# A change to a kernel

A Trainium2 kernel in Tile for eight cores. Each change is traced through the code before it is run; then its result is given, and at the end why.

## The reference

~~~python
import numpy as np
import jax
import jax.numpy as jnp
def _softmax(x, axis=-1):
    return jax.nn.softmax(x, axis=axis)
def _gelu(x):
    return jax.nn.gelu(x, approximate=True)
def _silu(x):
    return jax.nn.silu(x)
def _sigmoid(x):
    return jax.nn.sigmoid(x)
def _layernorm(x, axis=-1, eps=1e-05):
    m = jnp.mean(x, axis=axis, keepdims=True)
    v = jnp.var(x, axis=axis, keepdims=True)
    return (x - m) / jnp.sqrt(v + eps)
def _scatter_add(tgt, idx, src, axis=0):
    return tgt.at[idx].add(src)
def _segment_sum(src, seg, n):
    return jax.ops.segment_sum(src, seg, n)
kernel_name = 'mk_adj_preln_d1_adj_r2_9347f2'
def setup_float32(seed: int=0):
    np.random.seed(seed)
    _w = jnp.asarray
    def _rec_inputs():
        import jax
        import jax.numpy as jnp
        _gk = jax.random.key(0)
        x = 7.22e-05 + 1 * jax.random.normal(jax.random.fold_in(_gk, 1), (32, 256, 512), jnp.float32)
        _a = jax.random.bernoulli(jax.random.fold_in(_gk, 2), 0.0078125, (32, 256, 256))
        _a = jnp.logical_or(_a, jnp.swapaxes(_a, -1, -2))
        _a = jnp.logical_or(_a, jnp.eye(256, dtype=bool))
        _af = _a.astype(jnp.float32)
        _af = _af * jax.random.uniform(jax.random.fold_in(_gk, 3), (32, 256, 256), jnp.float32, 0.05, 4.42607)
        adj = _af
        return (x, adj)
    x, adj = _rec_inputs()
    def _L0_gnn_setup():
        import jax, jax.numpy as jnp
        import numpy as np
        NUM_HEADS = 16
        key = jax.random.key(0)
        ks = jax.random.split(key, 7)
        B, N, D = (16, 256, 512)
        return {'x': jax.random.normal(ks[0], (B, N, D), dtype=jnp.float32), 'spatial_encoding': jax.random.normal(ks[1], (B, N, N), dtype=jnp.float32), 'edge_encoding': jax.random.normal(ks[2], (B, N, N), dtype=jnp.float32), 'Wq': jax.random.normal(ks[3], (D, D), dtype=jnp.float32) * D ** (-0.5), 'Wk': jax.random.normal(ks[4], (D, D), dtype=jnp.float32) * D ** (-0.5), 'Wv': jax.random.normal(ks[5], (D, D), dtype=jnp.float32) * D ** (-0.5), 'Wo': jax.random.normal(ks[6], (D, D), dtype=jnp.float32) * D ** (-0.5)}
    _L0_gnn_all = _L0_gnn_setup()
    _L0_gnn_in = {k: v for k, v in _L0_gnn_all.items() if k in ('Wq', 'Wk', 'Wv', 'Wo')}
    del _L0_gnn_all
    return {'x': x, 'adj': adj, 'L0_gnn_Wq': _L0_gnn_in['Wq'], 'L0_gnn_Wk': _L0_gnn_in['Wk'], 'L0_gnn_Wv': _L0_gnn_in['Wv'], 'L0_gnn_Wo': _L0_gnn_in['Wo']}
def reference_float32(x, adj, L0_gnn_Wq, L0_gnn_Wk, L0_gnn_Wv, L0_gnn_Wo):
    import jax
    import jax.numpy as jnp
    def _L0_gnn_ref(x, spatial_encoding, edge_encoding, Wq, Wk, Wv, Wo):
        import jax, jax.numpy as jnp
        import numpy as np
        NUM_HEADS = 16
        B, N, D = x.shape
        H = NUM_HEADS
        hd = D // H
        scale = D ** (-0.5)
        def split_heads(t):
            return t.reshape(B, N, H, hd).transpose(0, 2, 1, 3)
        q = split_heads(x @ Wq.T)
        k = split_heads(x @ Wk.T)
        v = split_heads(x @ Wv.T)
        bias = (spatial_encoding + edge_encoding)[:, None]
        a = jnp.einsum('bhnd,bhmd->bhnm', q, k) * scale + bias
        row_nonzero = jnp.any(a != 0, axis=-1, keepdims=True)
        a = jnp.where(row_nonzero, a, -jnp.inf)
        p = jax.nn.softmax(a, axis=-1)
        p = jnp.where(jnp.isnan(p), 0.0, p)
        o = jnp.einsum('bhnm,bhmd->bhnd', p, v)
        o = o.transpose(0, 2, 1, 3).reshape(B, N, D)
        return o @ Wo.T
    h = jnp.maximum(_layernorm(x, axis=-1), 0.0)
    x = x + _L0_gnn_ref(h, adj, adj, L0_gnn_Wq, L0_gnn_Wk, L0_gnn_Wv, L0_gnn_Wo)
    return x
_drawn_inputs = setup_float32
def setup_float32(seed=0):
    import zlib
    import numpy as np
    out = dict(_drawn_inputs(seed))
    spreads = {}
    factors = {'L0_gnn_Wq': 3.433, 'L0_gnn_Wk': 3.386}
    for name, (base, spread) in spreads.items():
        noise = np.random.default_rng([zlib.crc32(name.encode()), seed]).standard_normal(out[name].shape)
        drawn = base * np.exp(spread * noise) if base else spread * noise
        out[name] = jnp.asarray(drawn.astype(out[name].dtype))
    for name, factor in factors.items():
        out[name] = (out[name] * factor).astype(out[name].dtype)
    return out
def setup_inputs():
    return {k: jnp.asarray(v).astype(jnp.bfloat16) for k, v in setup_float32(0).items()}
def reference(**inputs):
    out = reference_float32(**{k: v.astype(jnp.float32) for k, v in inputs.items()})
    return jax.tree.map(lambda v: v.astype(jnp.bfloat16), out)
~~~

## The kernel

This version passes the check below.

~~~python
from concourse import bass, mybir
from concourse.masks import make_identity
from concourse.libnrt import (
    PhysicalAddress,
    get_dma_mask_from_physical,
    logical_to_physical_core_id,
)
A = mybir.ActivationFunctionType
ALU = mybir.AluOpType
ET = mybir.EngineType
BF = mybir.dt.bfloat16
F32 = mybir.dt.float32
NB = 4
D = 512
N = 256
H = 16
SCALE = 512.0 ** -0.5
EPS = 1e-5
R_LO, R_HI = 1e-30, 1e6
BIAS_LO, BIAS_HI = 1e-30, 900.0
FLAGS = 18
def input_shard_spec():
    return {}
def _to_rank0(arm):
    base = arm.logical - arm.logical % 8
    dst = logical_to_physical_core_id(base)
    pa = PhysicalAddress.from_phys(dst, node_id=arm.node_id_4)
    return pa, get_dma_mask_from_physical(arm.pa.phys, dst)
def _arrivals(arm):
    base = arm.logical - arm.logical % 8
    masks = [
        get_dma_mask_from_physical(logical_to_physical_core_id(base + q), arm.pa.phys)
        for q in range(1, 8)
    ]
    return sum(bin(m).count("1") for m in masks)
def kernel(tc, ins, outs):
    nc = tc.nc
    x, adj, out = ins["x"], ins["adj"], outs[0]
    wq, wk, wv, wo = (ins["L0_gnn_" + n] for n in ("Wq", "Wk", "Wv", "Wo"))
    outv = out.rearrange("(r b) (c p) d -> p r b c d", b=NB, p=128)
    with (
        tc.sbuf_pool(name="const", bufs=1) as cp,
        tc.sbuf_pool(name="work", bufs=2) as wp,
        tc.sbuf_pool(name="small", bufs=4) as sp,
        tc.psum_pool(name="ps_s", bufs=2) as ps_s,
        tc.psum_pool(name="ps_o", bufs=1) as ps_o,
        tc.psum_pool(name="ps_m", bufs=3) as ps_m,
    ):
        land = [cp.tile([128, 7, D + FLAGS * (i == 7)], BF, name=f"land{i}") for i in range(8)]
        xs = [cp.tile([128, 2, D], BF, name=f"x{b}") for b in range(NB)]
        ad = [cp.tile([128, 2, N], BF, name=f"adj{b}") for b in range(NB)]
        wraw = {n: cp.tile([128, m, D], BF, name="raw_" + n) for n, m in (("q", 2), ("k", 2))}
        vpart_raw = cp.tile([128, 2, 128], BF, name="vpart_raw")
        vpart = cp.tile([128, 2, 128], BF, name="vpart")
        wvT = cp.tile([128, 4, D], BF, name="wvT")
        part_raw = cp.tile([128, 4, 128], BF, name="part_raw")
        part = cp.tile([128, 4, 128], BF, name="part")
        parts = cp.tile([128, 8, 4, 128], BF, name="parts")
        def load_w(eng, n, t, lo=0, hi=4):
            eng.dma_start(
                out=wraw[n][:, lo:hi, :],
                in_=t[lo * 128:hi * 128, :].rearrange("(c p) d -> p c d", p=128),
            )
        def load_x(eng, b, r, lo=0, hi=2):
            eng.dma_start(
                out=xs[b][:, lo:hi, :],
                in_=x[r * NB + b, lo * 128:hi * 128, :].rearrange("(c p) d -> p c d", p=128),
            )
        def load_adj(eng, b, r):
            eng.dma_start(out=ad[b][:], in_=adj[r * NB + b].rearrange("(c p) d -> p c d", p=128))
        def load_block(dst, t, r):
            d, e = r // 2 * 128, r % 2 * 256
            nc.sync.dma_start(out=dst, in_=t[e:e + 256, d:d + 128].rearrange("(c p) d -> p c d", p=128))
        def load_part(r):
            load_block(vpart_raw[:], wv, r)
            g, t, d = 2 + r // 4, (wq, wk)[r // 2 % 2], r % 2 * 256
            nc.sync.dma_start(
                out=part_raw[:, 0:2, :].rearrange("p a b -> p (a b)"), in_=t[g * 128:(g + 1) * 128, d:d + 256]
            )
            load_block(part_raw[:, 2:4, :], wo, r)
        for arm in tc.SwitchCoreId([ET.SP, ET.Activation], n=128):
            r = arm.logical % 8
            load_x(nc.sync, 0, r, 0, 1)
            load_w(nc.scalar, "q", wq, 0, 1)
            load_x(nc.sync, 0, r, 1, 2)
            load_w(nc.scalar, "k", wk, 0, 1)
            load_part(r)
            load_w(nc.sync, "q", wq, 1, 2)
            load_w(nc.scalar, "k", wk, 1, 2)
            load_adj(nc.sync, 0, r)
            load_x(nc.sync, 1, r)
        warm = cp.tile([128, D], BF, name="warm")
        nc.vector.memset(warm[:], 0.0)
        ident = cp.tile([128, 128], BF, name="ident")
        make_identity(nc, ident[:])
        half = cp.tile([128, 2, 1], F32, name="half")
        nc.gpsimd.memset(half[:], -0.5)
        nc.gpsimd.memset(land[7][:, :, D:], 1.0)
        ones = cp.tile([128, 1], BF, name="ones")
        nc.gpsimd.memset(ones[:], 1.0)
        vs = [cp.tile([128, 2, H, 33], BF, name=f"v{b}") for b in range(2)]
        for t in vs:
            nc.gpsimd.memset(t[:, :, :, 32:33], 1.0)
        wqkT = [cp.tile([128, 2, 4, 128], BF, name=f"wqkT{g}") for g in range(2)]
        def qk_weight(g, i, d):
            if g < 2:
                return wqkT[g][:, i, d, :]
            return parts[:, (g - 2) * 4 + i * 2 + d // 2, d % 2, :]
        def wo_weight(g, lo=0, hi=2):
            return parts[:, 2 * g + lo:2 * g + hi, 2:4, :].rearrange("p r a b -> p r (a b)")
        def evac(eng, dst, src):
            if eng is nc.scalar:
                eng.activation(dst, src, A.Copy)
            else:
                eng.tensor_copy(dst, src)
        def transpose_rows(dst, n, g):
            for d in range(4):
                nc.tensor.transpose(dst[:, d, :], wraw[n][:, g, d * 128:(d + 1) * 128], ident[:])
        def transpose_qk_pe(g, pool, tag):
            pt = pool.tile([128, 2, 4, 128], BF, name="pt_w", tag=tag)
            for i, n in enumerate("qk"):
                transpose_rows(pt[:, i], n, g)
            return pt
        def transpose_qk(g, eng):
            evac(eng, wqkT[g][:], transpose_qk_pe(g, ps_m, "m")[:])
        def row_stats(src, mv):
            st = sp.tile([128, 6], F32, name="st")
            nc.vector.bn_stats(st[:], src)
            nc.vector.bn_aggr(mv, st[:])
        mvs = {}
        def rsqrt(mv, n):
            rstd = sp.tile([128, n, 1], F32, name="rstd")
            nc.vector.tensor_scalar(out=rstd[:], in0=mv[:, :, 1:2], scalar1=EPS, scalar2=None, op0=ALU.add)
            nc.gpsimd.tensor_tensor(out=rstd[:], in0=rstd[:], in1=half[:, 0:n], op=ALU.pow)
            return rstd
        def layernorm_stats(b, c):
            if c == 0:
                mvs[b] = sp.tile([128, 2, 2], F32, name="mv")
            row_stats(xs[b][:, c, :], mvs[b][:, c, :])
        def layernorm(b):
            xh = wp.tile([128, 2, D], BF, name="xh")
            layernorm_stats(b, 1)
            mv = mvs[b]
            rstd = rsqrt(mv, 2)
            shift = sp.tile([128, 2, 1], F32, name="shift")
            nc.gpsimd.tensor_tensor(out=shift[:], in0=mv[:, :, 0:1], in1=rstd[:], op=ALU.mult)
            nc.gpsimd.tensor_scalar(out=shift[:], in0=shift[:], scalar1=-1.0, scalar2=None, op0=ALU.mult)
            for c in range(2):
                nc.gpsimd.tensor_scalar(
                    out=xh[:, c, :], in0=xs[b][:, c, :], scalar1=rstd[:, c, :], scalar2=shift[:, c, :],
                    op0=ALU.mult, op1=ALU.add,
                )
            return xh
        def first_layernorm():
            mvs, rstds, xhs = [], [], []
            for c in range(2):
                mv = sp.tile([128, 1, 2], F32, name="mv0")
                row_stats(xs[0][:, c, :], mv[:, 0, :])
                mvs.append(mv)
                rstds.append(rsqrt(mv, 1))
            def apply(c):
                t = wp.tile([128, D], BF, name="xh0")
                nc.vector.tensor_scalar(
                    out=t[:], in0=xs[0][:, c, :], scalar1=mvs[c][:, 0, 0:1], scalar2=rstds[c][:, 0, :],
                    op0=ALU.subtract, op1=ALU.mult,
                )
                xhs.append(t)
            apply(0)
            return xhs, lambda: apply(1)
        def h_transpose(b, xh, hT=None):
            pt = ps_m.tile([128, 4, N], BF, name="pt_h", tag="m")
            for d in range(4):
                for c in range(2):
                    nc.tensor.transpose(pt[:, d, c * 128:(c + 1) * 128], xh[:, c, d * 128:(d + 1) * 128], ident[:])
            if hT is None:
                hT = wp.tile([128, 4, N], BF, name="hT")
            nc.vector.tensor_scalar(out=hT[:], in0=pt[:], scalar1=0.0, scalar2=None, op0=ALU.max)
            return hT
        def first_h_half(c, xh, hT):
            pt = ps_m.tile([128, 4, 128], BF, name="pt_h0", tag="m")
            for d in range(4):
                nc.tensor.transpose(pt[:, d, :], xh[:, d * 128:(d + 1) * 128], ident[:])
            nc.vector.tensor_scalar(
                out=hT[:, :, c * 128:(c + 1) * 128], in0=pt[:], scalar1=0.0, scalar2=None, op0=ALU.max
            )
        def edge(b):
            pt = ps_m.tile([128, 2, N], BF, name="pt_a", tag="m")
            for m in range(2):
                for c in range(2):
                    nc.tensor.transpose(pt[:, m, c * 128:(c + 1) * 128], ad[b][:, c, m * 128:(m + 1) * 128], ident[:])
            E = wp.tile([128, 2, N], BF, name="E")
            nc.scalar.activation(E[:], pt[:], A.Exp, scale=2.0)
            return E
        def values(b, m, hT, eng=None):
            pv = ps_m.tile([128, D], F32, name="pv", tag="m")
            for d in range(4):
                nc.tensor.matmul(
                    pv[:], hT[:, d, m * 128:(m + 1) * 128], wvT[:, d, :], start=d == 0, stop=d == 3
                )
            evac(eng or (nc.scalar, nc.vector)[m], vs[b % 2][:, m, :, 0:32], pv[:].rearrange("p (h e) -> p h e", h=H))
        def first_qk_half(c, hT, pq, qk):
            cs = slice(c * 128, (c + 1) * 128)
            for i in range(2):
                for d in range(4):
                    nc.tensor.matmul(
                        pq[:, i, :], wqkT[0][:, i, d, :], hT[:, d, cs], start=d == 0, stop=d == 3
                    )
            nc.scalar.activation(qk[:, :, cs], pq[:], A.Copy)
        def qk_proj(b, g, hT, eng=None):
            pq = ps_m.tile([128, 2, N], F32, name="pq", tag="m")
            for i in range(2):
                for d in range(4):
                    nc.tensor.matmul(pq[:, i, :], qk_weight(g, i, d), hT[:, d, :], start=d == 0, stop=d == 3)
            qk = wp.tile([128, 2, N], BF, name="qk", bufs=6)
            evac(eng or nc.scalar, qk[:], pq[:])
            return qk
        def scores(qk):
            ss = [ps_s.tile([128, 2, 2, N], F32, name="s", tag="s") for _ in range(2)]
            for m in range(2):
                for h in range(4):
                    j = 32 * h
                    nc.tensor.matmul(
                        ss[h // 2][:, h % 2, m, :], qk[j:j + 32, 1, m * 128:(m + 1) * 128], qk[j:j + 32, 0, :],
                        start=True, stop=True, tile_position=(j, 0),
                    )
            ps = []
            for t in ss:
                p = wp.tile([128, 2, 2, N], BF, name="p", bufs=4)
                nc.scalar.activation(p[:], t[:], A.Exp, scale=SCALE)
                ps.append(p)
            return ps
        def scores_half(qks, c):
            ss = [ps_s.tile([128, 2, 2, 2, 128], F32, name="sh", tag="s") for _ in range(2)]
            for gi, t in enumerate(qks):
                for m in range(2):
                    for h in range(4):
                        j = 32 * h
                        nc.tensor.matmul(
                            ss[h // 2][:, h % 2, gi, m, :], t[j:j + 32, 1, m * 128:(m + 1) * 128],
                            t[j:j + 32, 0, c * 128:(c + 1) * 128], start=True, stop=True, tile_position=(j, 0),
                        )
            ps = []
            for t in ss:
                p = wp.tile([128, 2, 2, 2, 128], BF, name="p", bufs=4)
                nc.scalar.activation(p[:], t[:], A.Exp, scale=SCALE)
                ps.append(p)
            return ps
        def weight(p, E):
            pe = wp.tile([128, 2, 2, N], BF, name="pe", bufs=5)
            nc.vector.tensor_tensor(
                out=pe[:], in0=p[:], in1=E[:].unsqueeze(1).to_broadcast([128, 2, 2, N]), op=ALU.mult
            )
            return pe
        def weight_half(p, E, c):
            pe = wp.tile([128, 4, 2, 128], BF, name="pe", bufs=5)
            nc.vector.tensor_tensor(
                out=pe[:], in0=p[:].rearrange("p h g m n -> p (h g) m n"),
                in1=E[:, :, c * 128:(c + 1) * 128].unsqueeze(1).to_broadcast([128, 4, 2, 128]), op=ALU.mult,
            )
            return pe
        def attend(b, g, pr, pe, po):
            for i in range(2):
                hh = pr * 2 + i
                for c in range(2):
                    for m in range(2):
                        nc.tensor.matmul(
                            po[:, c, hh, :], pe[:, i, m, c * 128:(c + 1) * 128],
                            vs[b % 2][:, m, g * 4 + hh, :], start=m == 0, stop=m == 1,
                        )
        def attend_half(b, g, pr, pe, po):
            for i in range(2):
                for gi in range(2):
                    h = pr * 2 + i
                    for m in range(2):
                        nc.tensor.matmul(
                            po[:, gi, h, :], pe[:, i * 2 + gi, m, :], vs[b % 2][:, m, (g + gi) * 4 + h, :],
                            start=m == 0, stop=m == 1,
                        )
        rall = cp.tile([128, NB * 4, 2, 4], F32, name="rall")
        def normalize(u, po, dst):
            r = rall[:, u]
            nc.vector.reciprocal(r, po[:, :, :, 32])
            nc.vector.tensor_tensor(
                out=dst, in0=po[:, :, :, 0:32], in1=r.unsqueeze(3).to_broadcast([128, 2, 4, 32]), op=ALU.mult
            )
        asum = cp.tile([128, NB * 2], F32, name="asum")
        def bias_range(b):
            for c in range(2):
                t = wp.tile([128, N], BF, name="sq")
                nc.scalar.activation(t[:], ad[b][:, c, :], A.Square, accum_out=asum[:, 2 * b + c:2 * b + c + 1])
        sane = cp.tile([128, 2], F32, name="sane")
        def inside(out, v, lo, hi):
            n = v.shape[1]
            a1 = sp.tile([128, 64], F32, name="a1")
            nc.vector.tensor_scalar(out=a1[:, 0:n], in0=v, scalar1=lo, scalar2=None, op0=ALU.is_ge)
            nc.vector.scalar_tensor_tensor(
                out=a1[:, 0:n], in0=v, scalar=hi, in1=a1[:, 0:n], op0=ALU.is_le, op1=ALU.mult
            )
            nc.vector.tensor_reduce(out=out, in_=a1[:, 0:n], axis=mybir.AxisListType.X, op=ALU.min)
        def rows(u0, u1):
            return rall[:, u0:u1].rearrange("p u c h -> p (u c h)")
        def check_bias():
            inside(sane[:, 0:1], asum[:], BIAS_LO, BIAS_HI)
        def check_early():
            s2 = sp.tile([128, 1], F32, name="s2")
            inside(s2[:], rows(0, 8), R_LO, R_HI)
            nc.vector.tensor_tensor(out=sane[:, 1:2], in0=sane[:, 0:1], in1=s2[:], op=ALU.mult)
        def check_middle(dst):
            s3 = sp.tile([128, 1], F32, name="s3")
            inside(s3[:], rows(8, 14), R_LO, R_HI)
            nc.vector.tensor_tensor(out=dst, in0=sane[:, 1:2], in1=s3[:], op=ALU.mult)
        def check_late(dst):
            v = rows(14, 16)
            ge = sp.tile([128, 16], F32, name="ge")
            nc.vector.tensor_scalar(out=ge[:], in0=v, scalar1=R_LO, scalar2=None, op0=ALU.is_ge)
            nc.vector.scalar_tensor_tensor(
                out=dst, in0=v, scalar=R_HI, in1=ge[:], op0=ALU.is_le, op1=ALU.mult
            )
        def o_transpose(osb, c, oT):
            pt = ps_m.tile([128, 4, 128], BF, name="pt_o", tag="m")
            for g in range(4):
                nc.tensor.transpose(pt[:, g, :], osb[:, c, g, :], ident[:])
            nc.vector.tensor_copy(oT[:, c], pt[:])
        def project(b, c, oT, res, how):
            py = ps_m.tile([128, D], F32, name="py", tag="m")
            if how == "pe":
                nc.tensor.matmul(py[:], ident[:], xs[b][:, c, :], start=True, stop=False)
            for g in range(4):
                nc.tensor.matmul(
                    py[:], oT[:, c, g, :], wo_weight(g), start=g == 0 and how != "pe", stop=g == 3
                )
            if how == "dve":
                nc.vector.tensor_tensor(out=res, in0=py[:], in1=xs[b][:, c, :], op=ALU.add)
            elif how == "pe":
                evac(nc.scalar, res, py[:])
            else:
                y = wp.tile([128, D], F32, name="y")
                evac(nc.scalar, y[:], py[:])
                nc.gpsimd.tensor_tensor(out=res, in0=y[:], in1=xs[b][:, c, :], op=ALU.add)
        sent = []
        def deliver(cc, i, res):
            b, c = divmod(i, 2)
            sent.append(res)
            for arm in tc.SwitchCoreId([ET.Pool, ET.SP], n=128):
                r = arm.logical % 8
                if r == 0:
                    cc.wait_inc(cc.sems[i], _arrivals(arm), acquire=[land[i][:]])
                    nc.sync.dma_start(out=outv[:, 0, b, c, :], in_=res[:, 0:D])
                    nc.sync.dma_start(out=outv[:, 1:8, b, c, :], in_=land[i][:, :, 0:D])
                else:
                    pa, mask = _to_rank0(arm)
                    cc.remote_dma(
                        land[i][:, r - 1, :], res[:], remote_sem=cc.sems[i],
                        pid=pa.pnc, routing_id=pa.rid, dma_engine_mask=mask, local_sem=cc.sems[10],
                    )
        def slow_batch(i):
            xb = cp.tile([128, 2, D], BF, name="s_x")
            nc.sync.dma_start(out=xb[:], in_=x[bass.ds(i, 1)].rearrange("o (c p) d -> p (o c) d", p=128))
            ab = cp.tile([128, 2, N], BF, name="s_adj")
            nc.sync.dma_start(out=ab[:], in_=adj[bass.ds(i, 1)].rearrange("o (c p) d -> p (o c) d", p=128))
            bias = cp.tile([128, 2, N], F32, name="s_bias")
            nc.vector.tensor_scalar(out=bias[:], in0=ab[:], scalar1=2.0, scalar2=None, op0=ALU.mult)
            xn = cp.tile([128, 2, D], BF, name="s_xh")
            mv = sp.tile([128, 2, 2], F32, name="s_mv", bufs=1)
            for c in range(2):
                row_stats(xb[:, c, :], mv[:, c, :])
            rstd = rsqrt(mv, 2)
            for c in range(2):
                nc.vector.tensor_scalar(
                    out=xn[:, c, :], in0=xb[:, c, :], scalar1=mv[:, c, 0:1], scalar2=rstd[:, c, :],
                    op0=ALU.subtract, op1=ALU.mult,
                )
            ht = cp.tile([128, 4, N], BF, name="s_hT")
            h_transpose(0, xn, ht)
            v = cp.tile([128, 2, D], BF, name="s_v")
            for m in range(2):
                pv = ps_m.tile([128, D], F32, name="pv", tag="m")
                for d in range(4):
                    nc.tensor.matmul(
                        pv[:], ht[:, d, m * 128:(m + 1) * 128], wvT[:, d, :], start=d == 0, stop=d == 3
                    )
                nc.vector.tensor_copy(v[:, m, :], pv[:])
            o = cp.tile([128, 2, 4, 128], BF, name="s_o")
            ot = cp.tile([128, 2, 4, 128], BF, name="s_oT")
            for g in range(4):
                qkg = qk_proj(0, g, ht)
                for k in range(2):
                    heads = [(i, c) for i in range(2) for c in range(2)]
                    s_ = ps_s.tile([128, 2, 2, N], F32, name="s_s", tag="s")
                    for i, c in heads:
                        j = 64 * k + 32 * i
                        nc.tensor.matmul(
                            s_[:, i, c, :], qkg[j:j + 32, 0, c * 128:(c + 1) * 128], qkg[j:j + 32, 1, :],
                            start=True, stop=True, tile_position=(j, 0),
                        )
                    a = wp.tile([128, 2, 2, N], F32, name="s_a")
                    nc.vector.scalar_tensor_tensor(
                        out=a[:], in0=s_[:], scalar=SCALE, in1=bias[:].unsqueeze(1).to_broadcast([128, 2, 2, N]),
                        op0=ALU.mult, op1=ALU.add,
                    )
                    top = sp.tile([128, 4, 2, 2], F32, name="s_top")
                    nc.vector.tensor_reduce(
                        out=top[:, 0], in_=a[:], axis=mybir.AxisListType.X, op=ALU.max, negate=True
                    )
                    nc.vector.tensor_reduce(
                        out=top[:, 1], in_=a[:], axis=mybir.AxisListType.X, op=ALU.max,
                        apply_absolute_value=True,
                    )
                    w = wp.tile([128, 2, 2, N], BF, name="s_p")
                    for i, c in heads:
                        nc.scalar.activation(
                            w[:, i, c, :], a[:, i, c, :], A.Exp, bias=top[:, 0, i, c:c + 1], scale=1.0,
                            accum_out=top[:, 2, i, c:c + 1],
                        )
                    nc.vector.reciprocal(top[:, 3], top[:, 2])
                    nc.vector.scalar_tensor_tensor(
                        out=top[:, 3], in0=top[:, 1], scalar=0.0, in1=top[:, 3], op0=ALU.is_gt, op1=ALU.mult
                    )
                    pt = ps_m.tile([128, 2, 2, 2, 128], BF, name="s_pt", tag="m")
                    for i, c in heads:
                        for m in range(2):
                            nc.tensor.transpose(pt[:, i, c, m, :], w[:, i, c, m * 128:(m + 1) * 128], ident[:])
                    wt = wp.tile([128, 2, 2, 2, 128], BF, name="s_wt")
                    nc.vector.tensor_copy(wt[:], pt[:])
                    po = ps_o.tile([128, 2, 2, 32], F32, name="s_po", tag="o")
                    for i, c in heads:
                        j = g * 128 + 64 * k + 32 * i
                        for m in range(2):
                            nc.tensor.matmul(
                                po[:, i, c, :], wt[:, i, c, m, :], v[:, m, j:j + 32], start=m == 0, stop=m == 1
                            )
                    nc.vector.tensor_tensor(
                        out=o[:, :, g, 64 * k:64 * k + 64].rearrange("p c (i e) -> p i c e", i=2), in0=po[:],
                        in1=top[:, 3].unsqueeze(3).to_broadcast([128, 2, 2, 32]), op=ALU.mult,
                    )
            for c in range(2):
                o_transpose(o, c, ot)
                py = ps_m.tile([128, D], F32, name="py", tag="m")
                for g in range(4):
                    nc.tensor.matmul(py[:], ot[:, c, g, :], wo_weight(g), start=g == 0, stop=g == 3)
                y = wp.tile([128, D], BF, name="s_y")
                nc.vector.tensor_tensor(out=y[:], in0=py[:], in1=xb[:, c, :], op=ALU.add)
                nc.sync.dma_start(
                    out=out[bass.ds(i, 1), c * 128:(c + 1) * 128, :].rearrange("o p d -> p (o d)"), in_=y[:]
                )
        hT, E, qk, xh, p, pe, po, osb, oT = {}, {}, {}, {}, {}, {}, {}, {}, {}
        py = {}
        cc = None
        def f_ln0(b):
            layernorm_stats(b, 0)
        def f_ln(b):
            xh[b] = layernorm(b)
        def f_h(b):
            hT[b] = h_transpose(b, xh[b])
        def f_e(b):
            E[b] = edge(b)
        def f_qk(b, g, eng=None):
            qk[b, g] = qk_proj(b, g, hT[b], eng)
        def f_arrived(i, t):
            cc.wait_inc(cc.sems[i], arrive[i], acquire=[t[:]])
        def f_v(b, m, eng=None):
            values(b, m, hT[b], eng)
        def f_ot(b, c):
            if c == 0:
                oT[b] = wp.tile([128, 2, 4, 128], BF, name="oT")
            o_transpose(osb[b], c, oT[b])
        def f_out(b, c, how="dve"):
            res = wp.tile([128, D], BF, name="res", bufs=8)
            project(b, c, oT[b], res[:], how)
            deliver(cc, b * 2 + c, res)
        def last_ot(gs):
            b = NB - 1
            pt = ps_m.tile([128, 2, 128], BF, name="pt_l", tag="m")
            for g in gs:
                nc.tensor.transpose(pt[:, g % 2, :], osb[b][:, 1, g, :], ident[:])
            nc.vector.tensor_copy(oT[b][:, 1, gs[0]:gs[0] + 2, :], pt[:])
        def last_mm(gs):
            b = NB - 1
            if gs[0] == 0:
                for k in range(2):
                    py[k] = ps_m.tile([128, 256], F32, name=f"py{k}", tag="m")
            for k in range(2):
                cols = slice(k * 256, (k + 1) * 256)
                if gs[0] == 0:
                    nc.tensor.matmul(py[k][:], ident[:], xs[b][:, 1, cols], start=True, stop=False)
                for g in gs:
                    nc.tensor.matmul(py[k][:], oT[b][:, 1, g, :], wo_weight(g, k, k + 1), start=False, stop=g == 3)
        FULL = 4 * (NB - 1)
        U = 4 * NB
        def f_s(u):
            if u < FULL:
                p[u] = scores(qk[divmod(u, 4)])
            else:
                c, g = (u - FULL) // 2, (u - FULL) % 2 * 2
                p[u] = scores_half([qk[NB - 1, g], qk[NB - 1, g + 1]], c)
        def f_w(u, i):
            if u < FULL:
                t = weight(p[u][i], E[u // 4])
            else:
                t = weight_half(p[u][i], E[NB - 1], (u - FULL) // 2)
            pe.setdefault(u, []).append(t)
        def f_p(u, pool=ps_o, tag="o"):
            if u < FULL:
                b, g = divmod(u, 4)
                po = pool.tile([128, 2, 4, 33], F32, name="po", tag=tag)
                if g == 0:
                    osb[b] = wp.tile([128, 2, 4, 128], BF, name="osb")
                for i in range(2):
                    attend(b, g, i, pe[u][i], po)
                dst = osb[b][:, :, g, :].rearrange("p c (h e) -> p c h e", h=4)
            else:
                b, c, g = NB - 1, (u - FULL) // 2, (u - FULL) % 2 * 2
                po = pool.tile([128, 2, 4, 33], F32, name="po", tag=tag)
                if u == FULL:
                    osb[b] = wp.tile([128, 2, 4, 128], BF, name="osb")
                for i in range(2):
                    attend_half(b, g, i, pe[u][i], po)
                dst = osb[b][:, c, g:g + 2, :].rearrange("p g (h e) -> p g h e", h=4)
            normalize(u, po, dst)
        def f_check():
            check_middle(res[:, D:D + 1])
        prog = {}
        S, W, P = (lambda u: (f_s, u)), (lambda u, i: (f_w, u, i)), (lambda u: (f_p, u))
        prog[0] = [S(0), (f_qk, 0, 1, nc.vector), (f_arrived, 8, wvT), (f_v, 0, 0), W(0, 0), W(0, 1)]
        prog[1] = [S(1), (f_v, 0, 1), W(1, 0), (f_arrived, 9, parts), (f_qk, 0, 2), P(0), W(1, 1)]
        zeroth = {u: [] for u in range(16)}
        first, second = {u: [] for u in range(16)}, {u: [] for u in range(16)}
        first[2] = [(f_h, 1), (f_qk, 0, 3), (f_e, 1)]
        second[2] = [(f_ln0, 2)]
        second[3] = [(f_v, 1, 0), (f_ln, 2)]
        for b in range(1, NB):
            u = 4 * b
            first[u] = [(f_v, b, 1)]
            if b + 1 < NB:
                zeroth[u + 1] = [(f_ot, b - 1, 0), (f_ot, b - 1, 1)]
                second[u + 1] = [(f_h, b + 1), (f_out, b - 1, 0)]
                second[u + 2] = [(f_out, b - 1, 1)]
                first[u + 2] = [(f_e, b + 1)]
                second[u + 3] = [(f_v, b + 1, 0)]
                if b + 2 < NB:
                    second[u + 2].append((f_ln0, b + 2))
                    second[u + 3].append((f_ln, b + 2))
        for b, u in enumerate((4, 5, 8, 9)):
            second[u].append((bias_range, b))
        second[10].append((check_bias,))
        second[11].append((check_early,))
        for u in range(2, U):
            prog[u] = [S(u)] + zeroth[u] + [P(u - 1)] + first[u] + [W(u, 0), W(u, 1)]
            if u + 2 < FULL + 2:
                prog[u].append((f_qk, *divmod(u + 2, 4)))
            prog[u] += second[u]
        prog[12] = [
            S(12), (f_qk, 3, 2), W(12, 0), P(11), (f_qk, 3, 3), W(12, 1), (f_ot, 2, 0), (f_ot, 2, 1),
        ]
        prog[13] = [S(13), (f_v, 3, 1), (f_out, 2, 0, "pe"), W(13, 0), W(13, 1)]
        prog[14] = [S(14), P(12), (f_p, 13, ps_m, "m"), (f_out, 2, 1, "pe"), W(14, 0), W(14, 1), (f_check,)]
        prog[15] = [S(15), (f_ot, 3, 0), P(14), W(15, 0), W(15, 1), (f_out, 3, 0, "pe"), (last_ot, (0, 1))]
        with (
            tc.collective(replica_groups=[list(range(8))], shared_outs=[t[:] for t in land] + [wvT[:], parts[:]], sems=11) as cc,
            tc.manual_schedule(engines={ET.PE, ET.Activation, ET.DVE, ET.Pool}),
        ):
            wps = ps_m.tile([128, D], F32, name="wps", tag="m")
            for _ in range(7):
                nc.tensor.matmul(wps[:], warm[:, 0:128], warm[:], start=True, stop=True)
            arrive = {}
            def broadcast(i, dst, src):
                arrive[i] = cc.remote_dma_broadcast_einops(
                    dst, src, remote_sem=cc.sems[i], repeat="R p f -> S p R f",
                )
            def blocks(src, dst, name):
                pt = ps_m.tile([128, 4, 128], BF, name=name, tag="m")
                n = src.shape[1]
                for k in range(n):
                    nc.tensor.transpose(pt[:, k, :], src[:, k, :], ident[:])
                return pt[:, 0:n, :]
            xh0, rest = first_layernorm()
            pt0 = ps_s.tile([128, 2, 4, 128], BF, name="pt_w", tag="s")
            transpose_rows(pt0[:, 0], "q", 0)
            ptv = blocks(vpart_raw, vpart, "pt_v")
            transpose_rows(pt0[:, 1], "k", 0)
            evac(nc.scalar, wqkT[0][:, 0], pt0[:, 0])
            evac(nc.vector, vpart[:], ptv)
            rest()
            broadcast(
                8, wvT[:].rearrange("p d (r f) -> p (d r) f", r=2), vpart[:].rearrange("p a b -> p (a b)")
            )
            evac(nc.scalar, wqkT[0][:, 1], pt0[:, 1])
            ptp = blocks(part_raw, part, "pt_p")
            evac(nc.scalar, part[:], ptp)
            broadcast(9, parts[:].rearrange("p r a b -> p r (a b)"), part[:].rearrange("p a b -> p (a b)"))
            hT[0] = wp.tile([128, 4, N], BF, name="hT")
            first_h_half(0, xh0[0], hT[0])
            pt1 = transpose_qk_pe(1, ps_o, "o")
            first_h_half(1, xh0[1], hT[0])
            f_e(0)
            evac(nc.vector, wqkT[1][:], pt1[:])
            for t in (ad[1], xs[2], ad[2], xs[3], ad[3]):
                nc.vector.memset(t[:, 0, 0:1], 0.0)
            for arm in tc.SwitchCoreId([ET.SP], n=128):
                r = arm.logical % 8
                load_adj(nc.sync, 1, r)
                for b in (2, 3):
                    load_x(nc.sync, b, r)
                    load_adj(nc.sync, b, r)
            qk[0, 0] = wp.tile([128, 2, N], BF, name="qk", bufs=6)
            for c in range(2):
                first_qk_half(c, hT[0], ps_s.tile([128, 2, 128], F32, name="pq0", tag="s"), qk[0, 0])
            f_ln0(1)
            f_ln(1)
            res = wp.tile([128, D + FLAGS], BF, name="res_last", bufs=1)
            nc.gpsimd.memset(res[:, D:D + 2], 1.0)
            for u in range(U):
                for f, *args in prog[u]:
                    f(*args)
            f_p(U - 1)
            last_mm((0, 1))
            last_ot((2, 3))
            check_late(res[:, D + 2:])
            last_mm((2, 3))
            evac(nc.scalar, res[:, 0:256], py[0][:])
            evac(nc.vector, res[:, 256:D], py[1][:])
            deliver(cc, 7, res)
            for arm in tc.SwitchCoreId([ET.Pool], n=128):
                if arm.logical % 8:
                    _, mask = _to_rank0(arm)
                    cc.wait_inc(cc.sems[10], 8 * bin(mask).count("1"), block_collective=True,
                                acquire_for_writing=[t[:] for t in sent])
            least = sp.tile([128, 2], F32, name="least")
            nc.vector.tensor_reduce(out=least[:, 0:1], in_=land[7][:, :, D:], axis=mybir.AxisListType.XY, op=ALU.min)
            nc.vector.tensor_reduce(out=least[:, 1:2], in_=res[:, D:], axis=mybir.AxisListType.X, op=ALU.min)
            bad = sp.tile([128, 1], BF, name="bad")
            nc.vector.tensor_scalar(out=bad[:], in0=least[:, 0:1], scalar1=least[:, 1:2], scalar2=0.5,
                                    op0=ALU.mult, op1=ALU.is_lt)
            cnt = ps_o.tile([1, 1], F32, name="cnt", tag="o")
            nc.tensor.matmul(cnt[:], bad[:], ones[:], start=True, stop=True)
            count = sp.tile([1, 1], mybir.dt.int32, name="count")
            nc.vector.tensor_copy(count[:], cnt[:])
        reg = nc.values_load(
            count[:], min_val=0, max_val=128,
            skip_runtime_bounds_check_because="the value only chooses a branch",
        )
        with tc.If(reg > 0):
            with tc.For_i(0, 32) as i:
                slow_batch(i)
~~~

## The check

Each version is built for the chip and then run in the instruction-level simulator with its race detector on. The run must end, and the outputs must be finite and agree with the reference within bounds. A version can fail by a data race, a semaphore race, a deadlock, NaN or inf, wrong values, a read of memory that it has not written, or a refusal by the build. The simulator fills memory that was never written with NaN and refuses most reads of bytes that still belong to an earlier tile. Tile gives a tile its slot at its first write; tiles of one tag take their slots in the order in which the code first writes them, while other ready work may be reordered; a deadlock over slots is found when the kernel is built. The race detector takes semaphore waits and drains, with what follows from them, as order. Queue order serves between TensorE's matmuls and transposes, except in the row-tile case below; on another engine it does not order a compute instruction's write after an earlier compute instruction's read, whatever the distance. It also counts as data races, when nothing orders them, two engines on one PSUM bank and 32-partition quadrant, reads included; two matmuls from different row tiles of one tiling mode into one bank and quadrant; and two Pool instructions in which different Q7 cores both read or both write the same 16 partitions, the cores being counted from each operand's start partition. A wait on an engine's compute instruction covers its earlier compute instructions. Most reads of SBUF or PSUM bytes last written under another tensor's name are refused, padding included.

## Change 1, to the kernel above

~~~diff
--- before.py
+++ after.py
@@ -16,7 +16,7 @@
 H = 16
 SCALE = 512.0 ** -0.5
 EPS = 1e-5
-R_LO, R_HI = 1e-30, 1e6
+R_LO, R_HI = 10.0, 1e6
 BIAS_LO, BIAS_HI = 1e-30, 900.0
 FLAGS = 18
 def input_shard_spec():
@@ -353,11 +353,11 @@
                         land[i][:, r - 1, :], res[:], remote_sem=cc.sems[i],
                         pid=pa.pnc, routing_id=pa.rid, dma_engine_mask=mask, local_sem=cc.sems[10],
                     )
-        def slow_batch(i):
+        def slow_batch(n):
             xb = cp.tile([128, 2, D], BF, name="s_x")
-            nc.sync.dma_start(out=xb[:], in_=x[bass.ds(i, 1)].rearrange("o (c p) d -> p (o c) d", p=128))
+            nc.sync.dma_start(out=xb[:], in_=x[bass.ds(n, 1)].rearrange("o (c p) d -> p (o c) d", p=128))
             ab = cp.tile([128, 2, N], BF, name="s_adj")
-            nc.sync.dma_start(out=ab[:], in_=adj[bass.ds(i, 1)].rearrange("o (c p) d -> p (o c) d", p=128))
+            nc.sync.dma_start(out=ab[:], in_=adj[bass.ds(n, 1)].rearrange("o (c p) d -> p (o c) d", p=128))
             bias = cp.tile([128, 2, N], F32, name="s_bias")
             nc.vector.tensor_scalar(out=bias[:], in0=ab[:], scalar1=2.0, scalar2=None, op0=ALU.mult)
             xn = cp.tile([128, 2, D], BF, name="s_xh")
@@ -441,7 +441,7 @@
                 y = wp.tile([128, D], BF, name="s_y")
                 nc.vector.tensor_tensor(out=y[:], in0=py[:], in1=xb[:, c, :], op=ALU.add)
                 nc.sync.dma_start(
-                    out=out[bass.ds(i, 1), c * 128:(c + 1) * 128, :].rearrange("o p d -> p (o d)"), in_=y[:]
+                    out=out[bass.ds(n, 1), c * 128:(c + 1) * 128, :].rearrange("o p d -> p (o d)"), in_=y[:]
                 )
         hT, E, qk, xh, p, pe, po, osb, oT = {}, {}, {}, {}, {}, {}, {}, {}, {}
         py = {}
~~~

### Trace

1. Hunks in order.
 - `R_LO` goes from 1e-30 to 10.0. It reaches `check_early`, `check_middle` and `check_late`, hence the flags in `res[:, D:]`, `bad`, `count` and the branch.
 - `slow_batch(i)` becomes `slow_batch(n)`, and the x and adj loads use `bass.ds(n, 1)`.
 - The store uses `out[bass.ds(n, 1), ...]`.
 - No tile, tag, semaphore or shape changes.

2. Which way does the branch go? `rall` holds reciprocals of sums of 256 terms exp(score)·exp(2·adj). Scores are of order one to a few, and exp(2·adj) is at least 1 for the non-negative adj. The sums are in the hundreds, so r is near 1e-3 and `is_ge` 10.0 gives 0. Early, middle and late flags become 0, `least` is 0, 0·x < 0.5 gives `bad` = 1 in 128 partitions, and `count` = 128. That is inside `max_val=128`. Every core takes `tc.If(reg > 0)`; on ranks 1 to 7 their own `res` flags are 0, while `land[7][:, :, D:]` there is 1.0 from the memset. The slow path now decides the output.

3. Does the rename change meaning? In the old body `for i, c in heads:` rebinds `i`, so the old store would have used Python 1 for every trip. With `n`, no statement in `slow_batch` rebinds the name: `m`, `g`, `k`, `i`, `c`, `d`, `j` are its loop names, and the `n` in `inside` and `rsqrt` is local to those functions. Trip 0 stores out[0], trip 17 out[17], trip 31 out[31]. All 32 batches are covered, two halves of 128 rows each.

4. Is the dynamic store legal? The pattern is [1,128,512] seen as `p (o d)`, 128×512, against `y` 128×512 in BF. The loads already merge a dynamic size-1 `o` the same way. The range 0 to 31 fits the 32 rows of `out`.

5. Are the slow path's sources written? `wvT` and `parts` arrived through `f_arrived` 8 and 9; `wqkT[0]`, `wqkT[1]`, `ident` and `half` are bufs=1 tiles written before the loop. `mv` is filled for c=0 and 1 before `rsqrt(mv, 2)`. `asum` already takes `accum_out` without a memset, so `top[:, 2]` needs none either.

6. Scores: `qkg[j:j+32, 0, c*128...]` stationary, keys moving, so rows are queries. `s_` is [2,2,256] fp32: i picks a 2 KiB bank. For k=0, j=0 writes bank 0 and j=32 writes bank 1; for k=1, 64 and 96 do the same in the next tile. Can two row tiles meet in one bank? Not within a tile; a slot comes back only after DVE has read it into `a`. The Trainium skill's PSUM page demands that separation of row tiles.

7. Arithmetic: a = s·SCALE + 2·adj, `top[:,0]` = −max, `top[:,1]` = max|a|, exp with that bias, sum in `top[:,2]`, reciprocal times (max|a| > 0). This matches the reference's softmax and its zero-row rule. `s_pt` is 1024 bf16 = 2 KiB, one bank, keys by queries. `s_po` sums m=0,1 with v columns g·128+64k+32i, the right head. Each group ends before the next `start` in that bank, so cleared bits lose nothing (PSUM page of the Trainium skill). `o` at 64k+32i keeps head order; `o_transpose` and four `wo_weight(g)` matmuls repeat the projection, and `xb` is added.

8. Could the fast stores in `deliver` land after the slow ones on rank 0? Both go to `out` on `nc.sync`, and queue order does not order DMA writes, by the Trainium skill's DMA page. Tile tracks write-after-write on accesses and emits the semaphores, and the stores are issued under it, so the later store waits. Between trips the back edge drains and puts a barrier across all engines, so `s_x`, `s_o` and `s_y` are not overwritten early.

9. Pool in the loop: one `pow` on 128 partitions per trip, in place from partition 0, each core on its own 16. Nothing crosses cores. Ranks 1 to 7 store into `out` too; how the check treats those copies is not printed, and nothing shows them shared.

10. Weighing: the branch is certain, and the fallback computes the same function with the store index now right. The riskiest access is the second writing of `out`, closed by Tile's dependency on `out` and by the store at `bass.ds(n, 1)`. The forecast is a pass; the remaining doubt is wrong values or a DRAM race in that path.

Verdict before the run: it passes the check (chance of passing: 77 in 100).

### Result

The version passed the check.

## Why change 1 passed

A near version gave wrong values:

~~~text
AssertionError: relative error 2.358636e-01 > 2e-2
assert 0.23586356932016134 < 0.02
~~~

From that version to this one:

~~~diff
--- before.py
+++ after.py
@@ -354,9 +354,9 @@
                         pid=pa.pnc, routing_id=pa.rid, dma_engine_mask=mask, local_sem=cc.sems[10],
                     )
-        def slow_batch(i):
+        def slow_batch(n):
             xb = cp.tile([128, 2, D], BF, name="s_x")
-            nc.sync.dma_start(out=xb[:], in_=x[bass.ds(i, 1)].rearrange("o (c p) d -> p (o c) d", p=128))
+            nc.sync.dma_start(out=xb[:], in_=x[bass.ds(n, 1)].rearrange("o (c p) d -> p (o c) d", p=128))
             ab = cp.tile([128, 2, N], BF, name="s_adj")
-            nc.sync.dma_start(out=ab[:], in_=adj[bass.ds(i, 1)].rearrange("o (c p) d -> p (o c) d", p=128))
+            nc.sync.dma_start(out=ab[:], in_=adj[bass.ds(n, 1)].rearrange("o (c p) d -> p (o c) d", p=128))
             bias = cp.tile([128, 2, N], F32, name="s_bias")
             nc.vector.tensor_scalar(out=bias[:], in0=ab[:], scalar1=2.0, scalar2=None, op0=ALU.mult)
@@ -442,5 +442,5 @@
                 nc.vector.tensor_tensor(out=y[:], in0=py[:], in1=xb[:, c, :], op=ALU.add)
                 nc.sync.dma_start(
-                    out=out[bass.ds(i, 1), c * 128:(c + 1) * 128, :].rearrange("o p d -> p (o d)"), in_=y[:]
+                    out=out[bass.ds(n, 1), c * 128:(c + 1) * 128, :].rearrange("o p d -> p (o d)"), in_=y[:]
                 )
         hT, E, qk, xh, p, pe, po, osb, oT = {}, {}, {}, {}, {}, {}, {}, {}, {}
~~~

With `R_LO` at 10.0, the early, middle and late row flags fail, because the row reciprocals lie far below 10. So `count` is positive and the loop over `slow_batch` rewrites `out`. The place where that could most easily break is the row index of the final store.

Inside the function, `for i, c in heads:` is a plain Python loop that runs while the kernel is traced. It rebinds `i`, and its last pair is (1, 1). In the near version the parameter is also `i`. The two loads at the top still see the loop register, but `out=out[bass.ds(i, 1), ...]` stands after the rebinding and is traced with the constant 1.

All 32 trips then store into batch 1, which ends holding batch 31's result. The other batches keep the fast path's values. One wrong batch among 32 fits the relative error of 0.2359: replacing one of 32 by an unrelated one gives about the square root of 2/32, or 0.25.

Here the parameter is `n`, which nothing in `slow_batch` rebinds, so `bass.ds(n, 1)` in the store names the batch that was loaded. The rule comes from the code: Python scoping at trace time. The first kernel holds the same shadowing, but its `R_LO` of 1e-30 leaves the branch untaken on these inputs.

On a chip. No chip run of this version is shown, and a pass in the simulator leaves that open.

The trace in hindsight. The forecast was right. Step 3 decided it: it names `for i, c in heads:`, the constant 1 and the unshadowed `n`; step 2 showed that the branch is taken. Step 2's "in the hundreds" and "r is near 1e-3" are rough estimates: the nonzero `adj` entries reach about 4.4, so exp(2·adj) reaches thousands, and many sums are larger and r smaller. Any sum of 256 terms of this size keeps r far below 10. Step 8 rested on Tile tracking both stores to `out`; the pass settles that for the simulator. Step 9 left open how copies stored by ranks 1 to 7 count; the run passes, without showing how they are compared.

To carry over. When a change makes a rarely taken path run, check that each index used late in a traced Python function still holds the loop register, and that no inner `for` has rebound its name.
